# A change to a kernel

A Trainium2 kernel in raw Bass. Each change is traced through the code before it is run; then its result is given, and at the end why.

## The reference

~~~python
import numpy as np
import jax
import jax.numpy as jnp
def _softmax(x, axis=-1):
    return jax.nn.softmax(x, axis=axis)
def _gelu(x):
    return jax.nn.gelu(x, approximate=True)
def _silu(x):
    return jax.nn.silu(x)
def _sigmoid(x):
    return jax.nn.sigmoid(x)
def _layernorm(x, axis=-1, eps=1e-05):
    m = jnp.mean(x, axis=axis, keepdims=True)
    v = jnp.var(x, axis=axis, keepdims=True)
    return (x - m) / jnp.sqrt(v + eps)
def _scatter_add(tgt, idx, src, axis=0):
    return tgt.at[idx].add(src)
def _segment_sum(src, seg, n):
    return jax.ops.segment_sum(src, seg, n)
kernel_name = 'mk_adj_resnorm_d1_adj_r2_c579a3'
def setup_inputs(seed: int=0):
    np.random.seed(seed)
    _w = jnp.asarray
    def _rec_inputs():
        import jax
        import jax.numpy as jnp
        _gk = jax.random.key(seed)
        x = -0.0002928 + 1 * jax.random.normal(jax.random.fold_in(_gk, 1), (4096, 256), jnp.float32)
        _a = jax.random.bernoulli(jax.random.fold_in(_gk, 2), 0.00195312, (4096, 4096))
        _a = jnp.logical_or(_a, jnp.swapaxes(_a, -1, -2))
        _a = jnp.logical_or(_a, jnp.eye(4096, dtype=bool))
        _af = _a.astype(jnp.float32)
        _af = _af * jax.random.uniform(jax.random.fold_in(_gk, 3), (4096, 4096), jnp.float32, 0.05, 5.41998)
        adj = _af
        return (x, adj)
    x, adj = _rec_inputs()
    def _L0_gnn_setup():
        import jax, jax.numpy as jnp
        import numpy as np
        N = 4096
        D = 256
        EPS = 1e-12
        key = jax.random.key(seed)
        k1, k2 = jax.random.split(key)
        cur = jax.random.normal(k1, (N, D), dtype=jnp.float32)
        incidence_m = jax.random.normal(k2, (N, N), dtype=jnp.float32)
        return {'cur': cur, 'incidence_m': incidence_m}
    _L0_gnn_all = _L0_gnn_setup()
    _L0_gnn_in = {k: v for k, v in _L0_gnn_all.items() if k in ()}
    del _L0_gnn_all
    return {'x': x, 'adj': adj}
def reference(x, adj):
    import jax
    import jax.numpy as jnp
    def _L0_gnn_ref(cur, incidence_m):
        import jax, jax.numpy as jnp
        import numpy as np
        N = 4096
        D = 256
        EPS = 1e-12
        mask = incidence_m > 0
        head = jax.lax.stop_gradient(mask.astype(incidence_m.dtype))
        head = head / jnp.maximum(jnp.sqrt(jnp.sum(head * head, axis=-1, keepdims=True)), EPS)
        inc = incidence_m + head
        edge_fea = inc @ cur
        edge_degree = jnp.sum(inc, axis=-1, keepdims=True)
        return edge_fea / edge_degree
    x = _layernorm(x + _L0_gnn_ref(x, adj), axis=-1)
    return x
_drawn_inputs = setup_inputs
def setup_inputs(seed=0):
    import zlib
    import numpy as np
    out = dict(_drawn_inputs(seed))
    spreads = {}
    factors = {}
    for name, (base, spread) in spreads.items():
        noise = np.random.default_rng([zlib.crc32(name.encode()), seed]).standard_normal(out[name].shape)
        drawn = base * np.exp(spread * noise) if base else spread * noise
        out[name] = jnp.asarray(drawn.astype(out[name].dtype))
    for name, factor in factors.items():
        out[name] = (out[name] * factor).astype(out[name].dtype)
    return out
~~~

## The kernel

This version passes the check below. Lines that stand in the diff are not repeated here, as marked.

~~~python
import concourse.bass as bass
from concourse import mybir
from contextlib import ExitStack
def gnn_resnorm_kernel(nc: bass.Bass, x: bass.AP, adj: bass.AP, out: bass.AP):
    fp32 = mybir.dt.float32
    fp32r = mybir.dt.float32r
    bf16 = mybir.dt.bfloat16
    ALU = mybir.AluOpType
    ACT = mybir.ActivationFunctionType
    P = 128
    N, D = x.shape
    TILES = N // P
    SQ = 32
    G = P // SQ
    COLS = N // G
    B = COLS // SQ
    NATIVE = 6
    SPLIT = B - NATIVE
# ... lines 19 to 26 stand in the diff
    x_rows = x.rearrange("(t p) d -> t p d", p=P)
    out_rows = out.rearrange("(t p) d -> t p d", p=P)
    ctx = ExitStack()
    with ctx:
        def sb(name, shape, dt):
            return ctx.enter_context(nc.sbuf_tensor(name, shape, dt))
        def pb(name, shape, dt):
            return ctx.enter_context(nc.psum_tensor(name, shape, dt))
        def sem(name):
            return ctx.enter_context(nc.semaphore(name))
# ... lines 37 to 48 stand in the diff
        norm = sb("norm", [P, 2, G], fp32)
        half = sb("half", [P, G], fp32)
        minus_half = sb("minus_half", [P, 1], fp32)
        sign_bias = sb("sign_bias", [P, 1], fp32)
        table_load = sb("table_load", [P, 1], fp32)
        quad_sum = sb("quad_sum", [P, P], fp32)
        own_quarter = sb("own_quarter", [P, G], fp32)
# ... lines 56 to 83 stand in the diff
        scaled_ready = sem("scaled_ready")
        inc_ready = sem("inc_ready")
        incT_ready = sem("incT_ready")
# ... lines 87 to 93 stand in the diff
        y_ready = sem("y_ready")
        var_ready = sem("var_ready")
        rstd_ready = sem("rstd_ready")
        result_ready = sem("result_ready")
# ... lines 98 to 123 stand in the diff
                sp.dma_start(xres[:, s, :], x_rows[t]).then_inc(xres_in[s], 16)
            def store(t, s):
# ... lines 126 to 147 stand in the diff
                    for k in range(G):
                        load_quarter(t, s, k, True)
                    store(t - 4, s)
                    load_residual(t - 2, s, True)
            for s in range(2):
                store(TILES - 4 + s, s)
                load_residual(TILES - 2 + s, s, True)
            for s in range(2):
                store(TILES - 2 + s, s)
            for s in range(2):
                sp.wait_ge(stored[s], 16 * PAIRS)
# ... lines 159 to 231 stand in the diff
            tile(TILES - 1, 1, PAIRS - 1, signs1=False, signs2=False)
        @block.gpsimd
        def _(pool):
            nc.gpsimd.memset(quad_sum[:, :], 0.0).then_inc(const_step, 1)
            nc.gpsimd.memset(half[:, :], 0.5)
            nc.gpsimd.memset(minus_half[:, :], -0.5)
            nc.gpsimd.memset(sign_bias[:, :], SIGN_BIAS)
            nc.gpsimd.memset(own_quarter[:, :], 0.0).then_inc(const_step, 1)
            pool.wait_ge(const_step, 2)
            for g in range(G):
                v = quad_sum[:, :].rearrange("p (g j) -> p g j", g=G)
                nc.gpsimd.affine_select(out=v, in_=v, compare_op=ALU.not_equal, fill=0.5, base=-SQ * g,
                                        pattern=[[0, G], [-1, SQ]], channel_multiplier=1).then_inc(const_step, 1)
                pool.wait_ge(const_step, 3 + g)
            for g in range(G):
# ... lines 247 to 301 stand in the diff
            tile(TILES - 1, 1, more=False)
            for s in range(2):
                rstd_of(TILES - 2 + s, s)
# ... lines 305 to 346 stand in the diff
                after(1)
                step(nc.vector.reciprocal(rdeg[:, :], deg[:, :]))
                yield
# ... lines 350 to 361 stand in the diff
                yield
                after(4)
                nc.vector.tensor_copy(stats_seen[:, :], stats[:, 0:1])
                step(nc.vector.bn_aggr(mean_var[:, s, :], stats[:, :]))
                yield
                after(5)
                nc.vector.tensor_scalar(var_eps[:, s:s + 1], mean_var[:, s, 1:2], EPS, None,
                                        ALU.add).then_inc(var_ready, 1)
                yield
            def normalise(t, s, u, reuse):
                dve.wait_ge(rstd_ready, t + 1)
                if reuse:
# ... lines 374 to 416 stand in the diff
                tile(2 * u, 0, u)
                tile(2 * u + 1, 1, u)
            tile(TILES - 2, 0, PAIRS - 1)
            tile(TILES - 1, 1, PAIRS - 1, more=False)
            normalise(TILES - 3, 1, PAIRS - 2, True)
            for s in range(2):
                for _ in residual(TILES - 2 + s, s, PAIRS - 1):
                    pass
# ... lines 425 to 491 stand in the diff
            tile(TILES - 1, 1, signs=False)
_INS = ["x", "adj"]
def kernel(**inputs):
    import numpy as _np
    import concourse.bacc as _bacc
    from concourse import mybir as _mybir
    from concourse.bass_utils import run_bass_kernel_spmd as _run
    nc = _bacc.Bacc("TRN2", target_bir_lowering=False, num_devices=1)
    arrays, args = {}, []
    for name in _INS:
        a = _np.ascontiguousarray(inputs[name])
        arrays[f"in_{name}_dram"] = a
        args.append(nc.dram_tensor(f"in_{name}_dram", a.shape, _mybir.dt.from_np(a.dtype), kind="ExternalInput").ap())
    shape = inputs["x"].shape
    args.append(nc.dram_tensor("out_0_dram", shape, _mybir.dt.float32, kind="ExternalOutput").ap())
    gnn_resnorm_kernel(nc, *args)
    r = _run(nc, [arrays], core_ids=[0])
    return r.results[0]["out_0_dram"]
~~~

## The check

Each version is built for the chip and then run in the instruction-level simulator with its race detector on. The run must end, and the outputs must be finite and agree with the reference within bounds. A version can fail by a data race, a semaphore race, a deadlock, NaN or inf, wrong values, a read of memory that it has not written, or a refusal by the build. The simulator fills memory that was never written with NaN and refuses most reads of bytes that still belong to an earlier tile.

## Change 1, to the kernel above

~~~diff
--- before.py
+++ after.py
@@ -19,8 +19,7 @@
     EPS = 1e-5
     SIGN_SCALE = 2.0 ** 60
     SIGN_BIAS = -2.0 ** -90
-    X_CHUNK = 16 * G
-    QUARTER_LOADED = 16 * G
+    FOUR_DMAS = 16 * G
     PORT_ORDER = [0, 2, 1, 3]
     adj_v = adj.rearrange("(t q r) (g c) -> t g r q c", q=G, r=SQ, g=G)
     x_v = x.rearrange("(g b j) d -> g j b d", g=G, j=SQ)
@@ -37,12 +36,18 @@
         raw = sb("raw", [P, 2, G, COLS], fp32)
         inc = sb("inc", [P, G, COLS], fp32)
         incT = sb("incT", [P, 2, B, G, SQ], fp32)
-        inc_hi = sb("inc_hi", [P, 2, SPLIT, G, SQ], fp32r)
-        inc_lo = sb("inc_lo", [P, 2, SPLIT, G, SQ], fp32r)
         x_split = sb("x_split", [P, SPLIT, 2, D], fp32r)
         x_native = sb("x_native", [P, NATIVE, D], fp32)
-        rows = sb("rows", [P, max(7, SPLIT - B // 2), D], fp32)
+        inc_split0 = sb("inc_split0", [P, 2, SPLIT, G, SQ], fp32r)
+        with nc.sbuf_tensor("x_stage", [P, SPLIT, D], fp32) as x_stage:
+            pass
+        inc_split1 = sb("inc_split1", [P, 2, SPLIT, G, SQ], fp32r)
+        inc_split = [inc_split0, inc_split1]
+        rows = sb("rows", [P, 7, D], fp32)
         xres = rows[:, 0:2, :]
+        y_main = rows[:, 2, :]
+        y = rows[:, 3:5, :]
+        result = rows[:, 5:7, :]
         sign_out = sb("sign_out", [P, COLS], bf16)
         part_sums = sb("part_sums", [P, 2, 2, G], fp32)
         count = sb("count", [P, 2, G], fp32)
@@ -56,28 +61,27 @@
         deg_pick = sb("deg_pick", [P, G], fp32)
         deg = sb("deg", [P, 1], fp32)
         rdeg = sb("rdeg", [P, 1], fp32)
-        y_main = rows[:, 2, :]
-        y = rows[:, 3:5, :]
         stats = sb("stats", [P, 6], fp32)
         stats_seen = sb("stats_seen", [P, 1], fp32)
         mean_var = sb("mean_var", [P, 2, 2], fp32)
         var_eps = sb("var_eps", [P, 2], fp32)
         rstd = sb("rstd", [P, 2], fp32)
-        result = rows[:, 5:7, :]
         scaled = [pb(f"scaled{i}", [P, COLS], fp32) for i in range(2)]
         edge = [pb(f"edge{i}", [P, 512], fp32) for i in range(2)]
         sums = [pb(f"sums{i}", [P, 512], fp32) for i in range(2)]
         raw_in = [[sem(f"raw_in{s}{k}") for k in range(G)] for s in range(2)]
-        x_in = [sem(f"x_in{i}") for i in range(2)]
+        x_in = [sem(f"x_in{i}") for i in range(4)]
         x_native_in = sem("x_native_in")
         x_hi_by_act = sem("x_hi_by_act")
-        x_hi_by_pool = sem("x_hi_by_pool")
         x_lo_by_pool = sem("x_lo_by_pool")
         x_lo_by_dve = sem("x_lo_by_dve")
         xres_in = [sem(f"xres_in{s}") for s in range(2)]
         consts_ready = sem("consts_ready")
         const_step = sem("const_step")
         signs_ready = sem("signs_ready")
+        first_summed = sem("first_summed")
+        first_count = sem("first_count")
+        first_norm = sem("first_norm")
         summed = sem("summed")
         count_ready = sem("count_ready")
         norm_ready = sem("norm_ready")
@@ -87,7 +91,6 @@
         hi_by_act = sem("hi_by_act")
         hi_by_pool = sem("hi_by_pool")
         lo_by_pool = sem("lo_by_pool")
-        lo_by_dve = sem("lo_by_dve")
         native_done = sem("native_done")
         edge_ready = sem("edge_ready")
         dve_step = sem("dve_step")
@@ -98,26 +101,31 @@
         stored = [sem(f"stored{s}") for s in range(2)]
         block = ctx.enter_context(nc.Block())
         PAIRS = TILES // 2
-        X_AT = [0, B // 4, B // 2, SPLIT]
+        FIRST_SPLIT = 2
+        X_AT = [0, 7, 14, 20, SPLIT]
+        X_LO_POOL = [0, 1]
+        X_LO_DVE = [2, 3]
         ACT_HI = [0, 3]
         POOL_HI = [1, 2]
-        STEPS = 5
-        def x_stage(c):
-            if c == 2:
-                return rows[:, 0:X_AT[3] - X_AT[2], :]
-            slot = incT[:, 1, :, :, :].rearrange("p b q j -> p (b q j)")
-            return slot[:, X_AT[c] * D:X_AT[c + 1] * D].rearrange("p (b d) -> p b d", d=D)
         def x_part(c, h):
             return x_split[:, X_AT[c]:X_AT[c + 1], h, :]
+        def x_staged(c):
+            return x_stage[:, X_AT[c]:X_AT[c + 1], :]
         def hi_of(s, q):
-            return inc_hi[:, s, :, q, :]
+            return inc_split[s][:, 0, :, q, :]
+        def lo_of(s, q):
+            return inc_split[s][:, 1, :, q, :]
+        def steps_to(t):
+            return 5 * t - FIRST_SPLIT if t >= FIRST_SPLIT else 4 * t
+        def load_piece(eng, t, s, k, g):
+            eng.dma_start(raw[SQ * g:SQ * (g + 1), s, k, :], adj_v[t, g, :, k, :]).then_inc(raw_in[s][k], 16)
         @block.sync
         def _(sp):
             def load_quarter(t, s, k, reuse):
                 if reuse:
                     sp.wait_ge(inc_ready, G * t - 2 * G + k + 1)
                 for g in PORT_ORDER:
-                    sp.dma_start(raw[SQ * g:SQ * (g + 1), s, k, :], adj_v[t, g, :, k, :]).then_inc(raw_in[s][k], 16)
+                    load_piece(sp, t, s, k, g)
             def load_residual(t, s, reuse):
                 if reuse:
                     sp.wait_ge(y_ready, t - 1)
@@ -126,22 +134,21 @@
                 sp.wait_ge(result_ready, t + 1)
                 sp.dma_start(out_rows[t], result[:, s, :]).then_inc(stored[s], 16)
             for k in range(G):
-                load_quarter(0, 0, k, False)
-            for g in range(G):
-                sp.dma_start(incT[SQ * g:SQ * (g + 1), 1, :, :, :].rearrange("p b q j -> p (b q j)"),
-                             x_v[g, :, 0:X_AT[2], :]).then_inc(x_in[0], 16)
-            for g in range(G):
+                for g in (0, 1):
+                    load_piece(sp, 0, 0, k, g)
+            for g in PORT_ORDER:
                 sp.dma_start(x_native[SQ * g:SQ * (g + 1), :, :], x_v[g, :, SPLIT:B, :]).then_inc(x_native_in, 16)
             for k in range(G):
                 load_quarter(1, 1, k, False)
-            for g in range(G):
-                sp.dma_start(rows[SQ * g:SQ * (g + 1), 0:SPLIT - X_AT[2], :],
-                             x_v[g, :, X_AT[2]:SPLIT, :]).then_inc(x_in[1], 16)
+            for c in range(4):
+                for g in PORT_ORDER:
+                    sp.dma_start(x_stage[SQ * g:SQ * (g + 1), X_AT[c]:X_AT[c + 1], :],
+                                 x_v[g, :, X_AT[c]:X_AT[c + 1], :]).then_inc(x_in[c], 16)
+            for s in range(2):
+                load_residual(s, s, False)
             for s in range(2):
                 for k in range(G):
                     load_quarter(2 + s, s, k, True)
-                sp.wait_ge(x_lo_by_pool, 2)
-                load_residual(s, s, False)
             with sp.Fori(2, PAIRS) as u:
                 for s in range(2):
                     t = 2 * u + s
@@ -159,73 +166,76 @@
         @block.scalar
         def _(act):
             def sign_quarter(t, s, u, q, first=False, reuse=True):
-                act.wait_ge(raw_in[s][q], (u + 1) * QUARTER_LOADED)
+                act.wait_ge(raw_in[s][q], (u + 1) * FOUR_DMAS)
                 if not first:
                     act.wait_ge(signs_ready, G * t + q)
                 if q == 0 and reuse:
-                    act.wait_ge(summed, t - 1)
+                    act.wait_ge(summed, t - 2)
                 nc.scalar.activation(sign_out[:, :], raw[:, s, q, :], ACT.Sign, scale=SIGN_SCALE,
                                      bias=sign_bias[:, 0:1], accum_out=part_sums[:, s, 1, q:q + 1]).then_inc(signs_ready, 1)
-            def scale_quarter(t, s, q, reuse):
-                if q == 0:
-                    act.wait_ge(norm_ready, t + 1)
-                if reuse or q >= 2:
+            def scale_quarter(t, s, q, first=False):
+                if first:
+                    act.wait_ge(first_norm, q + 1)
+                elif q == 0:
+                    act.wait_ge(norm_ready, t)
+                if not first or q >= 2:
                     act.wait_ge(inc_ready, G * t + q - 1)
                 nc.scalar.mul(scaled[q % 2][:, :], raw[:, s, q, :], norm[:, s, q:q + 1]).then_inc(scaled_ready, 1)
-            def round_quarter(t, s, q, reuse):
+            def round_quarter(t, s, q, reuse=True, staged=False):
                 if reuse:
                     act.wait_ge(edge_ready, t - 1)
+                if staged:
+                    act.wait_ge(x_lo_by_pool, len(X_LO_POOL))
+                    act.wait_ge(x_lo_by_dve, len(X_LO_DVE))
                 act.wait_ge(incT_ready, G * t + q + 1)
                 nc.scalar.copy(hi_of(s, q), incT[:, s, 0:SPLIT, q, :]).then_inc(hi_by_act, 1)
-            act.wait_ge(consts_ready, 1)
-            nc.scalar.activation(table_load[:, :], sign_bias[:, :], ACT.Sign)
-            def tile(t, s, u, signs1=True, signs2=True):
-                scale_quarter(t, s, 2, True)
+            def split_x_hi(c):
+                act.wait_ge(x_in[c], FOUR_DMAS)
+                nc.scalar.copy(x_part(c, 0), x_staged(c)).then_inc(x_hi_by_act, 1)
+            def tile(t, s, u, signs1=True, signs2=True, reuse=True, staged=False):
+                scale_quarter(t, s, 2)
                 if signs1:
                     sign_quarter(t + 1, 1 - s, u + s, 2)
                     sign_quarter(t + 1, 1 - s, u + s, 3)
-                round_quarter(t, s, 0, True)
-                scale_quarter(t, s, 3, True)
+                round_quarter(t, s, 0, reuse, staged)
+                scale_quarter(t, s, 3)
                 if signs2:
                     sign_quarter(t + 2, s, u + 1, 0)
                 if signs1:
-                    scale_quarter(t + 1, 1 - s, 0, True)
+                    scale_quarter(t + 1, 1 - s, 0)
                 if signs2:
                     sign_quarter(t + 2, s, u + 1, 1)
                 if signs1:
-                    scale_quarter(t + 1, 1 - s, 1, True)
-                round_quarter(t, s, 3, True)
+                    scale_quarter(t + 1, 1 - s, 1)
+                round_quarter(t, s, 3, reuse, staged)
+            for k in range(G):
+                for g in (2, 3):
+                    load_piece(act, 0, 0, k, g)
+            act.wait_ge(consts_ready, 1)
+            nc.scalar.activation(table_load[:, :], sign_bias[:, :], ACT.Sign)
+            sign_quarter(0, 0, 0, 0, first=True, reuse=False)
+            sign_quarter(0, 0, 0, 1, reuse=False)
+            scale_quarter(0, 0, 0, first=True)
+            sign_quarter(0, 0, 0, 2, reuse=False)
+            scale_quarter(0, 0, 1, first=True)
+            sign_quarter(0, 0, 0, 3, reuse=False)
+            scale_quarter(0, 0, 2, first=True)
+            scale_quarter(0, 0, 3, first=True)
             for q in range(G):
-                sign_quarter(0, 0, 0, q, first=(q == 0), reuse=False)
-            def split_x_hi(c):
-                act.wait_ge(x_in[c // 2], X_CHUNK)
-                nc.scalar.copy(x_part(c, 0), x_stage(c)).then_inc(x_hi_by_act, 1)
-            scale_quarter(0, 0, 0, False)
-            scale_quarter(0, 0, 1, False)
-            scale_quarter(0, 0, 2, False)
-            scale_quarter(0, 0, 3, False)
-            round_quarter(0, 0, 0, False)
-            split_x_hi(1)
-            for q in range(3):
                 sign_quarter(1, 1, 0, q, reuse=False)
-            round_quarter(0, 0, 3, False)
-            sign_quarter(1, 1, 0, 3, reuse=False)
-            split_x_hi(2)
-            scale_quarter(1, 1, 0, True)
-            scale_quarter(1, 1, 1, True)
-            sign_quarter(2, 0, 1, 0)
-            scale_quarter(1, 1, 2, True)
-            scale_quarter(1, 1, 3, True)
-            sign_quarter(2, 0, 1, 1)
-            round_quarter(1, 1, 0, False)
-            sign_quarter(2, 0, 1, 2)
-            sign_quarter(2, 0, 1, 3)
-            round_quarter(1, 1, 3, False)
-            scale_quarter(2, 0, 0, True)
-            scale_quarter(2, 0, 1, True)
+            for q in range(G):
+                scale_quarter(1, 1, q)
+            for c in range(4):
+                split_x_hi(c)
+            for q in range(G):
+                sign_quarter(2, 0, 1, q, reuse=False)
+            scale_quarter(2, 0, 0)
+            scale_quarter(2, 0, 1)
             sign_quarter(3, 1, 1, 0)
             sign_quarter(3, 1, 1, 1)
-            with act.Fori(1, PAIRS - 1) as u:
+            tile(2, 0, 1, reuse=False)
+            tile(3, 1, 1, staged=True)
+            with act.Fori(2, PAIRS - 1) as u:
                 tile(2 * u, 0, u)
                 tile(2 * u + 1, 1, u)
             tile(TILES - 2, 0, PAIRS - 1, signs2=False)
@@ -247,55 +257,55 @@
                 last = nc.gpsimd.memset(own_quarter[SQ * g:SQ * (g + 1), g:g + 1], 2.0)
             last.then_inc(consts_ready, 1)
             def norm_of(t, s):
-                pool.wait_ge(count_ready, t + 1)
+                pool.wait_ge(count_ready, t)
                 nc.gpsimd.tensor_tensor(norm[:, s, :], count[:, s, :], half[:, :], ALU.pow).then_inc(norm_ready, 1)
             def rstd_of(t, s):
                 pool.wait_ge(var_ready, t + 1)
                 nc.gpsimd.tensor_tensor(rstd[:, s:s + 1], var_eps[:, s:s + 1], minus_half[:, :],
                                         ALU.pow).then_inc(rstd_ready, 1)
-            def low_quarter(t, s, q, reuse=False, behind=None, also=0):
+            def low_quarter(t, s, q, reuse=False, behind=None):
                 if reuse:
                     pool.wait_ge(edge_ready, t - 1)
                 if behind is not None:
                     pool.wait_ge(incT_ready, G * t + behind + 1)
+                t_split = t - FIRST_SPLIT
                 if q in ACT_HI:
-                    pool.wait_ge(hi_by_act, len(ACT_HI) * t + ACT_HI.index(q) + 1)
+                    pool.wait_ge(hi_by_act, len(ACT_HI) * t_split + ACT_HI.index(q) + 1)
                 else:
-                    pool.wait_ge(hi_by_pool, len(POOL_HI) * t + POOL_HI.index(q) + 1)
-                nc.gpsimd.tensor_tensor(inc_lo[:, s, :, q, :], incT[:, s, 0:SPLIT, q, :], hi_of(s, q).bitcast(fp32),
-                                        ALU.subtract).then_inc(lo_by_pool, 1 + also)
+                    pool.wait_ge(hi_by_pool, len(POOL_HI) * t_split + POOL_HI.index(q) + 1)
+                nc.gpsimd.tensor_tensor(lo_of(s, q), incT[:, s, 0:SPLIT, q, :], hi_of(s, q).bitcast(fp32),
+                                        ALU.subtract).then_inc(lo_by_pool, 1)
             def round_quarter(t, s, q):
                 nc.gpsimd.tensor_scalar(hi_of(s, q), incT[:, s, 0:SPLIT, q, :], 1.0, 1.0,
                                         ALU.mult, ALU.mult).then_inc(hi_by_pool, 1)
-            norm_of(0, 0)
-            pool.wait_ge(x_in[0], X_CHUNK)
-            nc.gpsimd.tensor_scalar(x_part(0, 0), x_stage(0), 1.0, 1.0, ALU.mult, ALU.mult).then_inc(x_hi_by_pool, 1)
-            pool.wait_ge(x_hi_by_pool, 1)
-            nc.gpsimd.tensor_tensor(x_part(0, 1), x_stage(0), x_part(0, 0).bitcast(fp32),
-                                    ALU.subtract).then_inc(x_lo_by_pool, 1)
-            def tile(t, s, reuse=True, more=True):
-                if more and reuse:
+            def split_x_lo(c):
+                pool.wait_ge(x_hi_by_act, c + 1)
+                nc.gpsimd.tensor_tensor(x_part(c, 1), x_staged(c), x_part(c, 0).bitcast(fp32),
+                                        ALU.subtract).then_inc(x_lo_by_pool, 1)
+            def tile(t, s, reuse=True, staged=False, more=True):
+                if more:
                     norm_of(t + 1, 1 - s)
+                if staged:
+                    pool.wait_ge(x_hi_by_act, len(X_AT) - 1)
+                    pool.wait_ge(x_lo_by_dve, len(X_LO_DVE))
                 low_quarter(t, s, 0, reuse, behind=1)
                 round_quarter(t, s, 1)
-                if reuse:
-                    rstd_of(t - 2, s)
-                else:
-                    norm_of(t + 1, 1 - s)
+                rstd_of(t - 2, s)
                 low_quarter(t, s, 1, behind=2)
                 round_quarter(t, s, 2)
                 low_quarter(t, s, 2)
                 low_quarter(t, s, 3)
-            low_quarter(0, 0, 0, behind=2)
-            round_quarter(0, 0, 1)
-            round_quarter(0, 0, 2)
-            low_quarter(0, 0, 1, also=2)
+            for q in range(G):
+                pool.wait_ge(first_count, q + 1)
+                nc.gpsimd.tensor_tensor(norm[:, 0, q:q + 1], count[:, 0, q:q + 1], half[:, 0:1],
+                                        ALU.pow).then_inc(first_norm, 1)
             norm_of(1, 1)
-            pool.wait_ge(x_hi_by_act, 2)
-            nc.gpsimd.tensor_tensor(x_part(2, 1), x_stage(2), x_part(2, 0).bitcast(fp32),
-                                    ALU.subtract).then_inc(x_lo_by_pool, 1)
-            tile(1, 1, reuse=False)
-            with pool.Fori(1, PAIRS - 1) as u:
+            for c in X_LO_POOL:
+                split_x_lo(c)
+            norm_of(2, 0)
+            tile(2, 0, reuse=False)
+            tile(3, 1, staged=True)
+            with pool.Fori(2, PAIRS - 1) as u:
                 tile(2 * u, 0)
                 tile(2 * u + 1, 1)
             tile(TILES - 2, 0)
@@ -305,42 +315,41 @@
         @block.vector
         def _(dve):
             def split_x_lo(c):
-                dve.wait_ge(x_hi_by_act, 1)
-                nc.vector.tensor_tensor(x_part(c, 1), x_stage(c), x_part(c, 0).bitcast(fp32),
+                dve.wait_ge(x_hi_by_act, c + 1)
+                nc.vector.tensor_tensor(x_part(c, 1), x_staged(c), x_part(c, 0).bitcast(fp32),
                                         ALU.subtract).then_inc(x_lo_by_dve, 1)
-            def low_quarter(t, s, q):
-                if q in ACT_HI:
-                    dve.wait_ge(hi_by_act, ACT_HI.index(q) + 1)
-                else:
-                    dve.wait_ge(hi_by_pool, POOL_HI.index(q) + 1)
-                nc.vector.tensor_tensor(inc_lo[:, s, :, q, :], incT[:, s, 0:SPLIT, q, :], hi_of(s, q).bitcast(fp32),
-                                        ALU.subtract).then_inc(lo_by_dve, 1)
+            def first_count_of(q):
+                dve.wait_ge(first_summed, q + 1)
+                nc.vector.tensor_scalar(count[:, 0, q:q + 1], sums[0][:, G + q:G + q + 1], float(N // 2), 1.0,
+                                        ALU.add, ALU.max).then_inc(first_count, 1)
             def count_of(t, s):
-                dve.wait_ge(summed, t + 1)
+                dve.wait_ge(summed, t)
                 nc.vector.tensor_scalar(count[:, s, :], sums[s][:, G:2 * G], float(N // 2), 1.0,
                                         ALU.add, ALU.max).then_inc(count_ready, 1)
-            def inc_quarter(t, s, q, reuse, reuse_deg):
+            def inc_quarter(t, s, q, reuse=True, reuse_deg=True):
                 if reuse:
                     dve.wait_ge(incT_ready, G * t - G + q + 1)
                 if reuse_deg and q == 0:
-                    dve.wait_ge(summed, t + 1)
+                    dve.wait_ge(summed, t)
                 dve.wait_ge(scaled_ready, G * t + q + 1)
                 nc.vector.scalar_tensor_tensor(inc[:, q, :], raw[:, s, q, :], 0.0, scaled[q % 2][:, :],
                                                ALU.is_gt, ALU.add,
                                                accum_out=part_sums[:, s, 0, q:q + 1]).then_inc(inc_ready, 1)
-            def transpose_quarter(t, s, q, reuse):
-                if reuse and q == 0:
-                    dve.wait_ge(lo_by_pool, G * t - G)
-                    dve.wait_ge(native_done, t - 1)
+            def transpose_quarter(t, s, q, slot_split=True, reuse_slot=True):
+                if q == 0:
+                    if slot_split:
+                        dve.wait_ge(lo_by_pool, G * (t - FIRST_SPLIT) - G)
+                    if reuse_slot:
+                        dve.wait_ge(native_done, t - 1)
                 dve.wait_ge(inc_ready, G * t + q + 1)
                 nc.vector.transpose(incT[:, s, :, q, :],
                                     inc[:, q, :].rearrange("p (b j) -> p b j", j=SQ)).then_inc(incT_ready, 1)
-            def residual(t, s, u):
+            def residual(t, s, u, native=False):
                 def step(ins):
                     ins.then_inc(dve_step, 1)
                 def after(k):
-                    dve.wait_ge(dve_step, STEPS * t + k)
-                dve.wait_ge(summed, t + 3)
+                    dve.wait_ge(dve_step, steps_to(t) + k - (1 if native and k > 2 else 0))
+                dve.wait_ge(summed, t + 2)
                 step(nc.vector.scalar_tensor_tensor(deg_pick[:, :], sums[s][:, 0:G], 1.0, own_quarter[:, :],
                                                     ALU.mult, ALU.mult, accum_out=deg[:, :]))
                 yield
@@ -350,12 +359,16 @@
                 dve.wait_ge(edge_ready, t + 1)
                 dve.wait_ge(xres_in[s], 16 * (u + 1))
                 after(2)
-                step(nc.vector.scalar_tensor_tensor(y_main[:, :], edge[s][:, D:2 * D], rdeg[:, :], xres[:, s, :],
-                                                    ALU.mult, ALU.add))
-                yield
-                after(3)
-                nc.vector.scalar_tensor_tensor(y[:, s, :], edge[s][:, 0:D], rdeg[:, :], y_main[:, :],
-                                               ALU.mult, ALU.add).then_inc(y_ready, 1)
+                if native:
+                    nc.vector.scalar_tensor_tensor(y[:, s, :], edge[s][:, 0:D], rdeg[:, :], xres[:, s, :],
+                                                   ALU.mult, ALU.add).then_inc(y_ready, 1)
+                else:
+                    step(nc.vector.scalar_tensor_tensor(y_main[:, :], edge[s][:, D:2 * D], rdeg[:, :], xres[:, s, :],
+                                                        ALU.mult, ALU.add))
+                    yield
+                    after(3)
+                    nc.vector.scalar_tensor_tensor(y[:, s, :], edge[s][:, 0:D], rdeg[:, :], y_main[:, :],
+                                                   ALU.mult, ALU.add).then_inc(y_ready, 1)
                 yield
                 dve.wait_ge(y_ready, t + 1)
                 step(nc.vector.bn_stats(stats[:, :], y[:, s, :]))
@@ -374,43 +387,48 @@
                     dve.wait_ge(stored[s], 16 * u)
                 nc.vector.tensor_scalar(result[:, s, :], y[:, s, :], mean_var[:, s, 0:1], rstd[:, s:s + 1],
                                         ALU.subtract, ALU.mult).then_inc(result_ready, 1)
-            def tile(t, s, u, reuse=True, before=True, reuse_slot=True, norm_before=True, reuse_result=True,
-                     more=True, x_chunk=None):
-                steps = residual(t - 2, s, u - 1) if before else iter(())
-                inc_quarter(t, s, 0, reuse, before)
+            def tile(t, s, u, native=False, slot_split=True, norm_before=True, reuse_result=True, more=True):
+                steps = residual(t - 2, s, u - 1, native)
+                inc_quarter(t, s, 0)
                 next(steps, None)
                 if norm_before:
                     normalise(t - 3, 1 - s, u - 2 + s, reuse_result)
-                inc_quarter(t, s, 1, reuse, before)
-                next(steps, None)
-                if x_chunk == 2:
-                    dve.wait_ge(x_lo_by_pool, 1)
-                    dve.wait_ge(x_lo_by_dve, 1)
-                transpose_quarter(t, s, 0, reuse_slot)
-                next(steps, None)
-                inc_quarter(t, s, 2, reuse, before)
-                next(steps, None)
-                if more and x_chunk is None:
+                inc_quarter(t, s, 1)
+                next(steps, None)
+                transpose_quarter(t, s, 0, slot_split)
+                next(steps, None)
+                inc_quarter(t, s, 2)
+                next(steps, None)
+                if more:
                     count_of(t + 1, 1 - s)
-                transpose_quarter(t, s, 1, reuse_slot)
-                next(steps, None)
-                inc_quarter(t, s, 3, reuse, before)
-                next(steps, None)
-                transpose_quarter(t, s, 2, reuse_slot)
-                next(steps, None)
-                transpose_quarter(t, s, 3, reuse_slot)
-                if x_chunk == 2:
-                    count_of(t + 1, 1 - s)
-                if x_chunk == 1:
-                    low_quarter(t, s, 2)
-                    low_quarter(t, s, 3)
-                    count_of(t + 1, 1 - s)
-                    split_x_lo(1)
-            count_of(0, 0)
-            tile(0, 0, 0, reuse=False, before=False, reuse_slot=False, norm_before=False, x_chunk=1)
-            tile(1, 1, 0, before=False, reuse_slot=False, norm_before=False, x_chunk=2)
-            tile(2, 0, 1, norm_before=False)
-            tile(3, 1, 1, reuse_result=False)
+                transpose_quarter(t, s, 1)
+                next(steps, None)
+                inc_quarter(t, s, 3)
+                next(steps, None)
+                transpose_quarter(t, s, 2)
+                next(steps, None)
+                transpose_quarter(t, s, 3)
+            first_count_of(0)
+            first_count_of(1)
+            inc_quarter(0, 0, 0, False, False)
+            first_count_of(2)
+            transpose_quarter(0, 0, 0, False, False)
+            inc_quarter(0, 0, 1, False, False)
+            first_count_of(3)
+            transpose_quarter(0, 0, 1)
+            inc_quarter(0, 0, 2, False, False)
+            transpose_quarter(0, 0, 2)
+            inc_quarter(0, 0, 3, False, False)
+            transpose_quarter(0, 0, 3)
+            count_of(1, 1)
+            for q in range(G):
+                inc_quarter(1, 1, q, True, False)
+                transpose_quarter(1, 1, q, False, False)
+            for c in X_LO_DVE:
+                split_x_lo(c)
+            count_of(2, 0)
+            tile(2, 0, 1, native=True, slot_split=False, norm_before=False)
+            tile(3, 1, 1, native=True, slot_split=False, reuse_result=False)
             tile(4, 0, 2, reuse_result=False)
             tile(5, 1, 2)
             with dve.Fori(3, PAIRS - 1) as u:
@@ -425,67 +443,83 @@
                 normalise(TILES - 2 + s, s, PAIRS - 1, True)
         @block.tensor
         def _(pe):
+            def sum_first(q):
+                pe.wait_ge(signs_ready, q + 1)
+                nc.tensor.matmul(sums[0][:, G + q:G + q + 1], quad_sum[:, :], part_sums[:, 0, 1, q:q + 1],
+                                 start=True, stop=True).then_inc(first_summed, 1)
             def sum_signs(t, s):
                 pe.wait_ge(signs_ready, G * t + G)
                 nc.tensor.matmul(sums[s][:, G:2 * G], quad_sum[:, :], part_sums[:, s, 1, :],
                                  start=True, stop=True).then_inc(summed, 1)
-            def sum_quadrants(t, s, reuse, signs):
+            def sum_quadrants(t, s, reuse=True, signs=True, first=False):
                 pe.wait_ge(incT_ready, G * t + G)
                 if signs:
                     pe.wait_ge(signs_ready, G * t + 3 * G)
-                pe.wait_ge(count_ready, t + 1)
-                if reuse:
-                    pe.wait_ge(dve_step, STEPS * t - 2 * STEPS + 1)
+                if first:
+                    pe.wait_ge(first_count, G)
+                else:
+                    pe.wait_ge(count_ready, t)
+                if reuse:
+                    pe.wait_ge(dve_step, steps_to(t - 2) + 1)
                 nc.tensor.matmul(sums[s][:, 0:2 * G], quad_sum[:, :],
                                  part_sums[:, s, :, :].rearrange("p k q -> p (k q)"),
                                  start=True, stop=True).then_inc(summed, 1)
-            def native_products(t, s, reuse, first, signs, sums_at):
+            def native_matmul(s, b, x_of_b, start, stop):
+                return nc.tensor.matmul(edge[s][:, 0:D], incT[:, s, b, :, :].rearrange("p q j -> p (q j)"), x_of_b,
+                                        start=start, stop=stop)
+            def native_tile(t, s, middle):
                 pe.wait_ge(incT_ready, G * t + G)
-                if reuse:
-                    pe.wait_ge(y_ready, t - 1)
+                if t == 0:
+                    pe.wait_ge(x_native_in, FOUR_DMAS)
+                for n in range(NATIVE):
+                    if n in middle:
+                        middle[n]()
+                    native_matmul(s, SPLIT + n, x_native[:, n, :], n == 0, False)
+                for b in range(SPLIT):
+                    if t == 0 and b in X_AT:
+                        pe.wait_ge(x_in[X_AT.index(b)], FOUR_DMAS)
+                    if NATIVE + b in middle:
+                        middle[NATIVE + b]()
+                    last = native_matmul(s, b, x_stage[:, b, :], False, b == SPLIT - 1)
+                return last
+            def native_products(t, s, signs):
+                pe.wait_ge(incT_ready, G * t + G)
+                pe.wait_ge(y_ready, t - 1)
+                for n in range(NATIVE):
+                    last = native_matmul(s, SPLIT + n, x_native[:, n, :], n == 0, False)
+                    if n == SUMS_AT:
+                        sum_quadrants(t, s, signs=signs)
+                last.then_inc(native_done, 1)
+            def split_products(t, s, first):
+                pe.wait_ge(lo_by_pool, G * (t - FIRST_SPLIT) + G)
                 if first:
-                    pe.wait_ge(x_native_in, X_CHUNK)
-                for n in range(NATIVE):
-                    last = nc.tensor.matmul(edge[s][:, 0:D], incT[:, s, SPLIT + n, :, :].rearrange("p q j -> p (q j)"),
-                                            x_native[:, n, :], start=(n == 0), stop=False)
-                    if n == sums_at:
-                        if first:
-                            sum_signs(1, 1)
-                        else:
-                            sum_quadrants(t, s, reuse, signs)
-                last.then_inc(native_done, 1)
-            def split_products(t, s, b0, b1, first):
-                if b0 == 0:
-                    pe.wait_ge(lo_by_pool, G * t + G)
-                    if first:
-                        pe.wait_ge(lo_by_dve, 2)
-                for b in range(b0, b1):
-                    if first and b in X_AT:
-                        if b == X_AT[1]:
-                            pe.wait_ge(x_lo_by_dve, 1)
-                        else:
-                            pe.wait_ge(x_lo_by_pool, 1 + X_AT.index(b) // 2)
+                    pe.wait_ge(x_lo_by_pool, len(X_LO_POOL))
+                    pe.wait_ge(x_lo_by_dve, len(X_LO_DVE))
+                for b in range(SPLIT):
                     for c0, c1 in ((0, D), (D, 2 * D)) if b == 0 else ((0, 2 * D),):
-                        nc.tensor.matmul(edge[s][:, c0:c1], inc_hi[:, s, b, :, :].rearrange("p q j -> p (q j)"),
+                        nc.tensor.matmul(edge[s][:, c0:c1], inc_split[s][:, 0, b, :, :].rearrange("p q j -> p (q j)"),
                                          x_split[:, b, :, :].rearrange("p h d -> p (h d)")[:, c0:c1],
                                          start=False, stop=False)
-                    last = nc.tensor.matmul(edge[s][:, D:2 * D], inc_lo[:, s, b, :, :].rearrange("p q j -> p (q j)"),
+                    last = nc.tensor.matmul(edge[s][:, D:2 * D], inc_split[s][:, 1, b, :, :].rearrange("p q j -> p (q j)"),
                                             x_split[:, b, 0, :], start=False, stop=(b == SPLIT - 1))
-                if b1 == SPLIT:
-                    last.then_inc(edge_ready, 1)
+                last.then_inc(edge_ready, 1)
+            SUMS_AT = 3
+            def tile(t, s, signs=True, first=False):
+                native_products(t, s, signs)
+                split_products(t, s, first)
             pe.wait_ge(consts_ready, 1)
-            sum_signs(0, 0)
-            SUMS_AT = 3
-            FIRST_SUMS_AT = 18
-            def tile(t, s, reuse=True, signs=True, first=False):
-                native_products(t, s, reuse, first, signs, SUMS_AT if reuse else NATIVE - 1)
-                split_products(t, s, 0, FIRST_SUMS_AT if first else SPLIT, first)
-                if first:
-                    sum_quadrants(t, s, False, True)
-                    split_products(t, s, FIRST_SUMS_AT, SPLIT, first)
-            tile(0, 0, reuse=False, first=True)
-            tile(1, 1, reuse=False)
-            with pe.Fori(1, PAIRS - 1) as u:
+            for q in range(G):
+                sum_first(q)
+            native_tile(0, 0, {3: lambda: sum_signs(1, 1)}).then_inc(native_done, 1)
+            pe.wait_ge(native_done, 1)
+            pe.nop().then_inc(edge_ready, 1)
+            native_tile(1, 1, {12: lambda: sum_quadrants(0, 0, reuse=False, first=True),
+                               26: lambda: sum_quadrants(1, 1, reuse=False)}).then_inc(native_done, 1)
+            pe.wait_ge(native_done, 2)
+            pe.nop().then_inc(edge_ready, 1)
+            tile(2, 0, first=True)
+            tile(3, 1)
+            with pe.Fori(2, PAIRS - 1) as u:
                 for s in range(2):
                     tile(2 * u + s, s)
             tile(TILES - 2, 0, signs=False)
~~~

### Trace

1. The diff in order.
 - Constants: X_CHUNK and QUARTER_LOADED become FOUR_DMAS = 64.
 - SBUF: inc_hi/inc_lo become inc_split0/1, `x_stage` is allocated and released just before inc_split1, and rows shrinks to 7.
 - Semaphores: x_in becomes four; x_hi_by_pool and lo_by_dve go; first_summed, first_count and first_norm come.
 - Helpers: X_AT = [0,7,14,20,26], `steps_to`, `load_piece`.
 - Sync: half of tile 0's loads move to ACT, and x goes to x_stage in four chunks.
 - ACT: per-quarter start of tile 0, summed and norm waits down by one, x split by ACT, loop from u=2.
 - Pool: per-quarter norm for tile 0, lo split of x chunks 0 and 1, split counts from tile 2.
 - DVE: per-quarter counts, native residual of four steps, x chunks 2 and 3.
 - PE: `sum_first`, fp32 `native_tile` for tiles 0 and 1, edge_ready raised by a nop.

2. Sizes. N=4096 and D=256 give TILES=32, G=4, COLS=1024, B=32, SPLIT=26. x_stage takes 26·256·4 = 26624 bytes per partition, and inc_split1 2·26·128·4 = 26624, so they may share one address. The large buffers are raw 32768, inc 16384, incT 32768, x_split 53248, x_native 6144, the two inc_splits 53248, rows 7168 and sign_out 2048: 203776 bytes. Small tensors add under 2 KiB. The usable space is about 212992, so it fits.

3. Does a write to inc_split1 hit x_stage while it is still read? The first writers come in tile 3. ACT's `round_quarter(3,1,0,True,True)` waits edge_ready ≥ 2, x_lo_by_pool ≥ 2 and x_lo_by_dve ≥ 2; the last also covers its own hi copies, since DVE's `split_x_lo(3)` waited x_hi_by_act ≥ 4. Pool's tile 3 waits x_hi_by_act ≥ 4, x_lo_by_dve ≥ 2 and, in low_quarter, edge_ready ≥ 2. PE's x_stage reads in tiles 0 and 1 end before `pe.wait_ge(native_done, 2)` and the second nop, so edge_ready = 2 covers them.

4. Is the nop's increment early? The Trainium skill's PSUM page warns that a trailing nop does not signal completion of earlier matmuls. Here native_done is raised by the last matmul itself, and the nop follows a wait on it. That wait closes it.

5. Tile 0's loads: SP issues g=0,1 and ACT g=2,3, each +16 on raw_in[0][k]. Only the total 64 meets `(u + 1) * FOUR_DMAS`. The next load of that slot waits inc_ready ≥ k+1, after the sign, scale and inc reads.

6. Summed: sum_signs(1,1) makes 1, sum_quadrants(0) makes 2, sum_quadrants(t) makes t+2. `count_of(t)` waits t: tile 1 gets 1, tile 2 gets 2. residual(t) waits t+2. Signs of t overwrite those read by sum_quadrants(t-4), whose value is t-2. Tile 2 skips this wait, but ACT's preceding scale_quarter(0,0,3) waited first_norm ≥ 4, which descends from all four sum_first reads. count_ready and norm_ready both reach t for tile t.

7. dve_step: native residuals do deg, rdeg, bn_stats, bn_aggr, which is four. steps_to(0..3) = 0, 4, 8, 13. The native offset turns after(4) into 3 and after(5) into 4. sum_quadrants(2) waits 1 and sum_quadrants(3) waits 5, each the deg_pick of t-2. In the loops `t >= FIRST_SPLIT` meets a loop value; its truth in Python is not printed, and the verdict does not rest on it.

8. Slots. transpose(2) waits native_done ≥ 1 and transpose(3) ≥ 2, so native reads of incT are over. transpose(4) waits lo_by_pool ≥ 4 and native_done ≥ 3; low quarters themselves waited for hi. Middle trip t=10: lo_by_pool ≥ 28, tile 8's last low quarter. Final t=31: lo_by_pool ≥ 112, again tile 29's last.

9. Deadlock at the start? ACT: sign 0, sign 1, scale 0 (first_norm 1). That needs Pool, DVE first_count_of(0), PE sum_first(0), and only sign 0. sum_quadrants(0) needs signs_ready 12: tile 2's signs need the reload after inc(0) and follow scale(1). norm(1) comes from sum_signs(1,1) in native tile 0. sum_quadrants(1) needs signs_ready 16; ACT reaches sign(3,3) after scale(2,0,2), which needs inc_ready 9, available once summed = 2. Pool's rstd_of(0) needs var_ready 1, issued after inc(2,3), which needs only ACT. No cycle appears.

10. PSUM in the new start. sums[0] is `[P, 512]` fp32, 2048 bytes, exactly one bank across 128 partitions. PE runs `sum_first(q)`: it waits `signs_ready, q + 1` and writes sums[0][:, 4+q]. DVE runs `first_count_of(q)`: it waits `first_summed, q + 1` and reads that column. Does anything hold sum_first(1) until first_count_of(0) has read? sum_first has no other wait. signs_ready = 2 comes from ACT's `sign_quarter(0, 0, 0, 1, reuse=False)`, which precedes `scale_quarter(0, 0, 0, first=True)` and so depends on neither DVE nor Pool. DVE may therefore read column 4 while PE writes column 5 of the same bank, in every quadrant.

11. The other pairs. Sign 2 follows scale 0, which descends from count 0, so sum_first(2) is after count 0 but not after count 1. Sign 3 follows scale 1, so sum_first(3) is after count 1 but not count 2. Three adjacent pairs are unordered. The columns are disjoint, so the bytes and values are right: each product is a single start/stop matmul. The Trainium skill's PSUM page says a TensorE write and a VectorE read in one bank and quadrant collide even at disjoint columns, and that guarding goes by bank and quadrant, not address.

12. Is that wait elsewhere? `sum_quadrants(0,0,first=True)` waits first_count ≥ 4, but only much later. The removed sum_signs(0,0) wrote all four columns at once, before the single count_of(0); its split form lost that order. For the other banks, edge[s] is guarded by y_ready ≥ t-1, scaled by inc_ready, and sums[1] by count_ready and dve_step.

13. Operands: ACT copies write fp32r to x_split, Pool and DVE subtract in SBUF, native matmuls pair fp32 with fp32, and PE waits for all four lo chunks before tile 2. Native residuals read only edge[:, 0:D], which was written.

14. Weighing. The x_stage overlay, counts and slots close. What remains is the unordered PE write and DVE read in the bank of sums[0] during tile 0. It needs an order-based or bank-aware check to be seen, since values survive and the sign interval may separate the accesses in time. The forecast is a data race of the PSUM bank kind, with a pass possible if only bytes are compared.

Verdict before the run: it fails with a data race (chance of passing: 40 in 100).

### Result

The version failed with a data race.

~~~text
PsumBankConflict: PSUM bank conflict (core 0): PE WRITE(sums0) and the earlier DVE READ(sums0) both use PSUM bank 6, partitions 0-31, and nothing orders them: the earlier instruction is DVE instruction #1 and engine PE is only synchronized with DVE instructions through #0.
Prior Instruction I-866 : DVE TensorScalarPtr wait:S[first_summed]>=1 out=[dt.float32@count_set:[[8, 128], [1, 1]]] in=[dt.float32@sums0_set+4:[[512, 128], [1, 1]], 2048, 1] op0=AluOpType.add reverse0=False op1=AluOpType.max reverse1=False apply_transpose=False is_tensor_scalar_addr=False is_scalar_tensor_tensor=False is_tensor_tensor_scan=False negate_second_output=False  update:S[first_count]++1
Current Instruction I-1400 :  PE Matmult wait:S[signs_ready]>=2 out=[dt.float32@sums0_set+5:[[512, 128], [1, 1]]] in=[dt.float32@part_sums_set+5:[[16, 128], [1, 1]], dt.float32@quad_sum_set:[[128, 128], [1, 128]]] start_tensor_calc=True stop_tensor_calc=True tile_size=(128, 128) tile_position=(0, 0)  update:S[first_summed]++1
Prior Instruction Traceback:
  File 
~~~

## Trying a fix

Steps 10 to 12 of the trace found this fault: instruction #1 of DVE is `first_count_of(0)` reading `sums0` at +4, and the PE write at +5 is `sum_first(1)`, waiting only for `signs_ready` 2. Both use bank 6, and PE has synchronized with DVE only through #0.

~~~diff
--- before.py
+++ after.py
@@ -446,4 +446,6 @@
             def sum_first(q):
                 pe.wait_ge(signs_ready, q + 1)
+                if q > 0:
+                    pe.wait_ge(first_count, q)
                 nc.tensor.matmul(sums[0][:, G + q:G + q + 1], quad_sum[:, :], part_sums[:, 0, 1, q:q + 1],
                                  start=True, stop=True).then_inc(first_summed, 1)
~~~

Each later `sum_first(q)` now follows the read by `first_count_of(q - 1)`, and `first_summed` already orders the opposite direction, so all three open pairs close. Count q needs only sum q, while DVE's intervening `inc_quarter` calls need earlier counts, so no cycle forms. The increments of `first_count` come from one queue in order. No memory is added. The main remaining risk is a fault in the `x_stage` overlay or the nop handoff, hidden by this early stop. Chance of passing: 83 in 100.

The patched version passed the check.

The run confirms that the added wait orders the pairs and that nothing else stops the check; the patched version was not run on a chip. The patch cures the fault. It gives up the overlap of each later `sum_first` with the preceding count, and `sum_first(3)` now also follows `inc_quarter(0, 0, 0)` in DVE's queue. A wait on `first_count` before ACT's later signs of tile 0 would also order them.

## Why change 1 failed

Two engines that access one bank in the same quadrant need an order between them, disjoint columns included; this comes from the skill's PSUM page, and the check enforces it. Before the change, one `sum_signs(0, 0)` wrote all four columns before one `count_of(0, 0)` read them, and `sum_quadrants` waited `count_ready`. On a chip an actual overlap raises `PSUM_COLLISION` and mostly corrupts the read, by that page; whether the timing overlaps was not run.

The trace in hindsight. The forecast was right, and steps 10 and 11 decided it.

Step 9 is false in "inc(2,3), which needs only ACT": DVE's `count_of(3, 1)` stands before it and waits `summed` at 3, raised by PE's `sum_quadrants(1, 1)`. No cycle follows, since that needs `signs_ready` 16, which ACT reaches without inc(2,3).

Step 10's "depends on neither DVE nor Pool" is too wide: ACT waits `consts_ready`, which Pool raises, before its first sign. That wait precedes every count, so it does not order the pair.

Step 13's "before tile 2" is loose: the wait for the lo chunks stands in `split_products`, after tile 2's native products, which do not read `x_split`.

Step 11's "the bytes and values are right" and step 14's "values survive" are false for a chip if the accesses overlap: the PSUM page says colliding readers mostly get wrong data.

The shared address for `x_stage` and `inc_split1` that step 2 allows rests on allocator behaviour, and step 7 left the loop-value comparison open. The patched version passed with both in place, so neither stopped the check.

To carry over. When one matmul and its reader are split into per-column pieces that stay in one PSUM bank and the same quadrants, check that each later matmul is ordered against the earlier piece's read, by its own wait or through another engine's, because order is needed per bank and quadrant, not per column.
